# A change to a kernel

A Trainium2 kernel in raw Bass. Each change is traced through the code before it is run; then its result is given, and at the end why.

## The inputs

From the reference program:

~~~python
kernel_name = 'mk_flamingo_gated_d1_seqx_r4_5d6da5'
~~~

The reference program's inputs, by name, type and shape:

~~~text
x: float32 [4, 1024, 256]
ctx_1024: float32 [4, 154, 256]
g_xattn: float32 [1]
g_ffn: float32 [1]
L0_xattn_Wk: float32 [256, 256]
L0_xattn_Wv: float32 [256, 256]
L0_xattn_Wq: float32 [256, 256]
L0_xattn_Wo: float32 [256, 256]
L0_xattn_p_params: float32 [16, 9]
L0_ffn_gate_w: float32 [8, 256]
L0_ffn_correction_bias: float32 [8]
L0_ffn_Wg: float32 [8, 256, 128]
L0_ffn_Wu: float32 [8, 256, 128]
L0_ffn_Wd: float32 [8, 128, 256]
L0_ffn_Wg_s: float32 [256, 128]
L0_ffn_Wu_s: float32 [256, 128]
L0_ffn_Wd_s: float32 [128, 256]
~~~

## The kernel

This version passes the check below. Parts that the changes do not touch are left out, as marked.

~~~python
from contextlib import ExitStack
import concourse.bass as bass
import numpy as np
from concourse import mybir
F32 = mybir.dt.float32
F32R = mybir.dt.float32r
ALU = mybir.AluOpType
ACT = mybir.ActivationFunctionType
AX_X = mybir.AxisListType.X
P = 128
B, S, D = 4, 1024, 256
KL = 154
KPAD = 160
H, HD = 16, 16
DIST = 4
KM = P - DIST
K1 = KL - KM
E, I = 8, 128
NT = S // P
C = D // P
HALF = 512
NSTK = H // 2
PAIR = 2 * KL
NG = H // 4
# ... lines 25 to 29 left out
ROW = 64
KQ = 3 * HD
KS = KQ + 2
# ... lines 33 to 41 left out
def constants():
# ... lines 43 to 61 left out
    for name, n in (("lower4", 4), ("lower8", E)):
        a, b = np.divmod(np.arange(n * n)[None], n)
# ... lines 64 to 66 left out
def attention(nc, outer, ctx, x1, tg, t):
    def sb(name, shape, dt=F32, where=ctx):
        return where.enter_context(nc.sbuf_tensor(name, shape, dt))
    def sem(name):
        return outer.enter_context(nc.semaphore(name))
# ... lines 72 to 81 stand in the diff
    vb = sb("vb", [P, NG, 4, 32], where=outer)
    ex = sb("ex", [P, NEX, HALF], where=outer)
    raw = sb("raw", [P, NG, HALF], where=outer)
    dent = sb("dent", [P, H * HALF // P], where=outer)
    at = sb("at", [P, 2, HALF], where=outer)
# ... lines 87 to 89 left out
    xth, xtl = sb("xth", [P, C, HALF], F32R), sb("xtl", [P, C, HALF], F32R)
    qh, ql = sb("qh", [P, C, HALF], F32R), sb("ql", [P, C, HALF], F32R)
    kp = sb("kp", [P, C, KL])
    kh, kl = sb("kh", [P, C, KL], F32R), sb("kl", [P, C, KL], F32R)
    q_buf = {i: sb(f"qs{i}", [P, NSTK, HALF], F32R) for i in (0, 2)}
    d0 = [sb(f"d0{part}", [P, H, P], F32R) for part in ("h", "l")]
    d0s = [sb(f"d0s{part}", [P, H, 32], F32R) for part in ("h", "l")]
    d1 = [sb(f"d1{part}", [P, H, 32], F32R) for part in ("h", "l")]
# ... lines 98 to 108 left out
    idr = sb("idr", [P, P], F32R)
# ... lines 110 to 112 left out
    q_buf[1] = sb("qs1", [P, NSTK, HALF], F32R)
    k_buf = [sb(f"ks{i}", [P, NSTK, KL], F32R) for i in range(2)]
    k2 = sb("k2", [P, NSTK, P], F32R)
    vs = sb("vs", [P, D + 64])
    mx, nm = sb("mx", [P, TU, H]), sb("nm", [P, TU, 2 * H])
    mt = sb("mt", [2 * H, HALF], F32R)
    raw_first = sb("raw_first", [P, NG, HALF])
    raws = (raw_first, raw)
    wq = raw[:, 0, :].rearrange("p (c d) -> p c d", c=C)
    q_d = nc.dram_tensor("q_d", (NU, 2, P, C * HALF), F32).ap()
    k_d = nc.dram_tensor("k_d", (B, 2, P, C * KL), F32).ap()
# ... lines 124 to 134 stand in the diff
    xT_ps, xT_hi, work_free = sem("xT_ps"), sem("xT_hi"), sem("work_free")
    k_ps, kh_s, kl_s, v_ps = sem("k_ps"), sem("k_hi"), sem("k_lo"), sem("v_ps")
    q_ps, q_hi = sem("q_ps"), sem("q_hi")
    qd_out, kd_out = sem("q_stored"), sem("k_stored")
    qs_in, ks_in, ms_in = sem("qs_in"), sem("ks_in"), sem("ms_in")
    k2_s, v_s = sem("k2"), sem("v")
    sm_ps, mx_s = sem("scores_ps"), sem("mx")
    r_ps, relc_s, d_s = sem("rel_ps"), sem("relc"), sem("d")
    nmh_s, nm_s, mT_ps, mT_s = sem("nm_hi"), sem("nm"), sem("mT_ps"), sem("mT")
    st_ps, exp_s, pva_ps, pv_ps, raw_s = sem("sT_ps"), sem("exp"), sem("pva_ps"), sem("pv_ps"), sem("raw")
# ... lines 145 to 162 stand in the diff
        if u > 0:
            work_uses += [("y", u - 1, 0), ("y", u - 1, 1)]
    work_uses += [("y", NU - 1, 0), ("y", NU - 1, 1)]
    USE = {use: i for i, use in enumerate(work_uses)}
    def bank(*use):
        return W[USE[use] % 2]
    def freed(*use):
        return USE[use] + 1
# ... lines 171 to 173 left out
    def kept(u):
        return raws[u % 2]
    def qs(u):
        return q_buf[u % RQ]
# ... lines 178 to 184 stand in the diff
        eng.wait_ge(raw_s, NG * NU)
    def residual_done(eng):
        eng.wait_ge(work_free, len(work_uses))
    def sync(sp, load_weights):
        for dst, src in ((cst[:], t["cst"][:, 0:NKEPT]), (raw[:, 1, 0:P], t["cst"][:, NKEPT:NKEPT + P])):
            sp.dma_start(dst, src).then_inc(w_in, 16)
        sp.dma_start(x1[:, 0:TU, :], t["x"][0][:, 0:TU, :]).then_inc(x_first, 16)
        for dst, src in ((raw[:, 0, :], t["wq"].rearrange("p c d -> p (c d)")), (rel[:], t["rel"]), (gates[:], t["gates"])):
            sp.dma_start(dst, src).then_inc(w_in, 16)
        sp.dma_start(ctxb[:], t["ctx"][0]).then_inc(c_in, 16)
        sp.dma_start(wk[:], t["wk"]).then_inc(wk_in, 16)
        sp.dma_start(x1[:, TU:NT, :], t["x"][0][:, TU:NT, :]).then_inc(x_in[0], 16)
        sp.dma_start(wv[:], t["wv"]).then_inc(kv_in, 16)
        sp.dma_start(wo[:], t["wo"]).then_inc(kv_in, 16)
        def q_store(u, part):
            sp.dma_start(q_d[u, part], (qh, ql)[part][:].rearrange("p c n -> p (c n)").bitcast(F32)).then_inc(qd_out, 16)
# ... lines 201 to 235 stand in the diff
                sp.dma_start(kept(u)[32 * j + HD:32 * j + 32, 0:2, :], kept(u)[32 * j:32 * j + HD, 2:4, :]).then_inc(shift_in, 16)
        def reciprocals_out(u):
            sp.wait_ge(rden_s, u + 1)
            sp.dma_start(rden_d.rearrange("j (p n) -> (j p) n", p=32), dent[:]).then_inc(rden_out, 16)
        def reciprocals_in(u):
# ... lines 241 to 304 stand in the diff
        def rstd_of(u):
            pool.wait_ge(mv_s, TU * (u + 1))
            nc.gpsimd.tensor_tensor(veps[:], mv[:, :, 1], con("eps"), ALU.add).then_inc(veps_s, 1)
            pool.wait_ge(veps_s, u + 1)
            if u > 0:
# ... lines 310 to 316 stand in the diff
        def values(b):
            pool.wait_ge(work_free, freed("v", b))
            if b > 0:
                pool.wait_ge(pv_ps, NG * 2 * b)
            nc.gpsimd.tensor_copy(va[:, :, 0:HD], vs[:, 0:D].rearrange("p (h d) -> p h d", h=H)).then_inc(v_s, 1)
            strip = con("strip").unsqueeze(1).unsqueeze(3).broadcast_to([P, NG, 4, HD])
            nc.gpsimd.tensor_tensor(vb[:, :, :, 0:HD], strip,
                                    vs[:, D:D + 64].rearrange("p (g d) -> p g d", g=NG).unsqueeze(2)
                                    .broadcast_to([P, NG, 4, HD]), ALU.mult).then_inc(v_s, 1)
        def rotated(b):
            n = 5 * b
            pool.wait_ge(relc_s, b + 1)
            shape = [P, 2 * H, 4, DIST]
            rot = con("rot").rearrange("p (r d) -> p r d", r=4).unsqueeze(1).broadcast_to(shape)
            nc.gpsimd.tensor_tensor(rotc[:], relc[:].unsqueeze(2).broadcast_to(shape), rot, ALU.mult).then_inc(rel_step, 1)
            pool.wait_ge(rel_step, n + 1)
            nc.gpsimd.tensor_tensor(rotc[:, :, :, 0:2], rotc[:, :, :, 0:2], rotc[:, :, :, 2:4], ALU.add).then_inc(rel_step, 1)
            pool.wait_ge(rel_step, n + 2)
            nc.gpsimd.tensor_tensor(relr[:], rotc[:, :, :, 0], rotc[:, :, :, 1], ALU.add).then_inc(rel_step, 1)
            pool.wait_ge(rel_step, n + 3)
            nc.gpsimd.tensor_copy(relr_h[:], relr[:]).then_inc(rel_step, 1)
            pool.wait_ge(rel_step, n + 4)
# ... lines 339 to 345 stand in the diff
                    part[:, tile * H:(tile + 1) * H, :].unsqueeze(2).broadcast_to([P, H, width // 4, 4]),
                    con(band).rearrange("p (a r) -> p a r", r=4).unsqueeze(1).broadcast_to([P, H, width // 4, 4]),
                    ALU.mult).then_inc(d_s, 1)
            def masked(out, causal, width):
                nc.gpsimd.tensor_tensor(out[:], out[:], con(causal).unsqueeze(1).broadcast_to([P, H, width]),
                                        ALU.add).then_inc(d_s, 1)
            pool.wait_ge(rel_step, 5 * b + 5)
            banded(d1[0], relr_h, 1, "band1", 32)
            pool.wait_ge(d_s, NDS * b + 1)
            masked(d1[0], "causal1", 32)
            banded(d1[1], relr_l, 1, "band1", 32)
            banded(d0[0], relr_h, 0, "band0", P)
            pool.wait_ge(d_s, NDS * b + 4)
            masked(d0[0], "causal0", P)
            banded(d0[1], relr_l, 0, "band0", P)
            pool.wait_ge(d_s, NDS * b + 6)
            for part in range(2):
                nc.gpsimd.tensor_copy(d0s[part][:, :, 0:DIST], d0[part][:, :, KM:P]).then_inc(d_s, 1)
        def unit(u):
            b = u // 2
            ahead = u < NU - 2
            if u % 2 == 0 and u > 0:
# ... lines 368 to 381 stand in the diff
        rstd_of(2)
        for u in range(NU):
            unit(u)
        return lambda: divide(NU - 2), lambda: divide(NU - 1)
    def scalar(act):
        act.wait_ge(w_in, 5 * 16)
        nc.scalar.activation(tg[:], gates[:], ACT.Tanh).then_inc(g_set, 1)
        nc.scalar.copy(idr[:], raw[:, 1, 0:P]).then_inc(const_set, 1)
# ... lines 390 to 393 left out
        def k_hi(b):
            act.wait_ge(work_free, freed("k", b))
            if b > 0:
                act.wait_ge(kd_out, 32 * b)
            nc.scalar.copy(kh[:], kp[:]).then_inc(kh_s, 1)
# ... lines 399 to 403 left out
                    act.wait_ge(r_ps, u // 2 + 1)
            nc.scalar.copy(qh[:, m, :], bank("q", u, m)[:]).then_inc(q_hi, 1)
        def short_chunk(b, a):
# ... lines 407 to 419 stand in the diff
                act.wait_ge(at_s, 2 * (u - 1))
            nc.scalar.copy(kept(u)[:, g, :], OT[:]).then_inc(raw_s, 1)
        def exponential(u, i):
            group = NG * u + i // 5
            n = NI * u + i
            short = i % 5 == 4
            if short and group > 0:
# ... lines 427 to 436 stand in the diff
                exponential(u, i)
                if i in (0, 1) and u % 2 == 0 and u > 0:
                    short_chunk(u // 2, i)
# ... lines 440 to 443 left out
                if ahead and i in X_HI:
                    x_hi(u + 2, X_HI.index(i))
                if ahead and i == K_HI and u % 2 == 0:
# ... lines 447 to 463 stand in the diff
    def vector(dve):
        dve.wait_ge(pool_set, 2)
        nc.vector.memset(va[:, :, HD:HD + 1], 1.0)
# ... lines 467 to 479 stand in the diff
            if u > 0:
                dve.wait_ge(veps_s, u)
                dve.wait_ge(xn_s, TU * u)
            for i in range(TU):
                nc.vector.bn_aggr(mv[:, i, :], stats[:, i, :]).then_inc(mv_s, 1)
        def normalised(u):
            dve.wait_ge(rstd_s, u + 1)
            if u > 0:
                dve.wait_ge(xT_ps, 2 * u)
            for i in range(TU):
                nc.vector.tensor_scalar(xn[:, i, :], x1[:, TU * u + i, :], mv[:, i, 0:1], rstd[:, i:i + 1],
                                        ALU.subtract, ALU.mult).then_inc(xn_s, 1)
        def x_lo(u, c):
            dve.wait_ge(xT_hi, 2 * u + c + 1)
            nc.vector.tensor_tensor(xtl[:, c, :], bank("x", u, c)[:], xth[:, c, :], ALU.subtract).then_inc(work_free, 1)
        def q_lo(u, m):
# ... lines 496 to 498 left out
            nc.vector.tensor_tensor(ql[:, m, :], bank("q", u, m)[:], qh[:, m, :], ALU.subtract).then_inc(work_free, 1)
        def k_in(b):
            dve.wait_ge(k_ps, b + 1)
            if b > 0:
                dve.wait_ge(kl_s, b)
            nc.vector.tensor_scalar(kp[:], bank("k", b)[:, 0:C * KL].rearrange("p (c k) -> p c k", c=C),
                                    rel[:, 2 * DIST:], None, ALU.add).then_inc(work_free, 1)
        def k_lo(b):
            dve.wait_ge(kh_s, b + 1)
            if b > 0:
                dve.wait_ge(kd_out, 32 * b)
            nc.vector.tensor_tensor(kl[:], kp[:], kh[:], ALU.subtract).then_inc(kl_s, 1)
        def rel_out(b):
            dve.wait_ge(r_ps, b + 1)
            if b > 0:
                dve.wait_ge(rel_step, 5 * (b - 1) + 1)
            for tile in range(2):
                done = nc.vector.tensor_copy(
                    relc[:, tile * H:(tile + 1) * H, :].rearrange("p (s a) d -> p a s d", a=2),
                    bank("r", b)[:, tile * ROW:(tile + 1) * ROW].rearrange("p (a s d) -> p a s d", a=2, s=NSTK))
                if tile == 1:
                    done.then_inc(relc_s, 1)
            dve.wait_ge(relc_s, b + 1)
            nc.vector.nop().then_inc(work_free, 1)
        def v_in(b):
            dve.wait_ge(v_ps, b + 1)
            if b > 0:
                dve.wait_ge(v_s, 2 * b)
            nc.vector.tensor_copy(vs[:], bank("v", b)[:, 0:D + 64]).then_inc(work_free, 1)
        def maximum(u, f):
# ... lines 529 to 553 stand in the diff
        def reciprocals(u):
            dve.wait_ge(den_in, 16 * (u + 1))
            nc.vector.reciprocal(dent[:], dent[:]).then_inc(rden_s, 1)
        def residual(u, pr):
            dve.wait_ge(y_ps, 2 * u + pr + 1)
            tile = TU * u + 2 * pr
            xs = x1[:, tile:tile + 2, :]
            nc.vector.scalar_tensor_tensor(xs, bank("y", u, pr)[:].rearrange("p (t d) -> p t d", t=2), tg[:, 0:1], xs,
                                           ALU.mult, ALU.add).then_inc(work_free, 1)
        def unit(u):
            ahead = u < NU - 2
# ... lines 565 to 578 stand in the diff
                    reciprocals(u - 1)
                if i == RV_OUT and ahead:
                    if u % 2:
                        v_in(u // 2 + 1)
                    else:
                        rel_out(u // 2 + 1)
                if u < NU - 3 and i in STATS:
                    tile_stats(u + 3, (2 * STATS.index(i), 2 * STATS.index(i) + 1))
                    if i == STATS[1]:
                        norm_stats(u + 3)
# ... lines 589 to 594 left out
        dve.wait_ge(x_first, 16)
# ... lines 596 to 599 left out
        nc.vector.scalar_tensor_tensor(wql[:], wq, SCALE, wqh[:], ALU.mult, ALU.subtract).then_inc(wq_set, 1)
        normalised(0)
# ... lines 602 to 604 left out
        nc.vector.tensor_tensor(relm[:], reld[:].unsqueeze(1).broadcast_to([P, 8, DIST]),
                                con("block").unsqueeze(2).broadcast_to([P, 8, DIST]), ALU.mult).then_inc(rel_set, 1)
        dve.wait_ge(rel_set, 2)
        nc.vector.tensor_copy(relh[:], relm[:]).then_inc(rel_set, 1)
        dve.wait_ge(rel_set, 3)
# ... lines 610 to 637 stand in the diff
        def residuals(u):
            for pr in range(2):
                residual(u, pr)
        return lambda: reciprocals(NU - 1), lambda: residuals(NU - 2), lambda: residuals(NU - 1)
    def tensor(pe):
        pe.wait_ge(const_set, 1)
        pe.wait_ge(wq_set, 2)
        ident = idr[:].bitcast(F32)
        def work(*use):
            if USE[use] > 1:
                pe.wait_ge(work_free, USE[use] - 1)
            return bank(*use)
        def transposes(u, c):
            w = work("x", u, c)
            pe.wait_ge(xn_s, TU * (u + 1))
            for j in range(TU):
                last_one = nc.tensor.transpose(w[:, j * P:(j + 1) * P], xn[:, j, c * P:(c + 1) * P], ident)
            last_one.then_inc(xT_ps, 1)
        def keys(b):
            pe.wait_ge(c_in, 16 * (b + 1))
            w = work("k", b)
            for m in range(2):
                for c in range(C):
                    last_one = nc.tensor.matmul(w[:, m * KL:(m + 1) * KL], wk[:, c, m * P:(m + 1) * P], ctxb[:, c, 0:KL],
                                                start=(c == 0), stop=(c == C - 1))
            last_one.then_inc(k_ps, 1)
        def values_in(b):
# ... lines 665 to 668 left out
            for j in range(4):
                for c in range(C):
                    last_one = nc.tensor.matmul(w[32 * j:32 * j + 32, D:D + 64], ctxb[:, c, KM:KM + 32],
                                                wv[:, c, :].rearrange("p (g j d) -> p g j d", g=NG, j=4)[:, :, j, :],
                                                start=(c == 0), stop=(c == C - 1))
            last_one.then_inc(v_ps, 1)
        def queries(u, m, pieces=range(C)):
            for c in pieces:
                if c == 0:
                    pe.wait_ge(work_free, freed("x", u, 1))
                    work("q", u, m)
                w = bank("q", u, m)
                for k, (wa, xa) in enumerate(((wql, xth), (wqh, xtl), (wqh, xth))):
                    last_one = nc.tensor.matmul(w[:], wa[:, c, m * P:(m + 1) * P], xa[:, c, :],
                                                start=(c == 0 and k == 0), stop=(c == C - 1 and k == 2))
                if c == C - 1:
                    last_one.then_inc(q_ps, 1)
        def relative(b):
            u = 2 * b
            pe.wait_ge(work_free, freed("q", u, 1))
            w = work("r", b)
            for tile in range(2):
                for m in range(2):
                    for k, (qa, ra) in enumerate(((ql, relh), (qh, rell), (qh, relh))):
                        col = tile * ROW + m * 8 * DIST
                        last_one = nc.tensor.matmul(w[:, col:col + 8 * DIST], qa[:, m, tile * P:(tile + 1) * P],
                                                    ra[:].rearrange("p s d -> p (s d)"), start=(k == 0), stop=(k == 2))
            last_one.then_inc(r_ps, 1)
        def fill(u, f):
            h, b = u % 2, u // 2
            tile, sp = fill_of(h, f)
# ... lines 700 to 728 stand in the diff
            for j in range(TU):
                last_one = nc.tensor.transpose(w[0:32, j * P:(j + 1) * P], nm[:, j, :], ident)
            last_one.then_inc(mT_ps, 1)
        def added(out, keys, q, corrections):
            for part in corrections:
# ... lines 734 to 762 stand in the diff
                                            start=(k == 0), stop=(k == 1))
            if h == 0:
                heads = slice(4 * g, 4 * g + 4)
                added(out, P, slice(KM, P), [part[:, heads, :] for part in d0s])
                last_one = added(out, P, slice(P, 2 * P), [part[:, heads, :] for part in d1])
            last_one.then_inc(st_ps, 1)
        def values(u, g, short):
            n = NI * u + 5 * g
            pe.wait_ge(exp_s, n + 4 + short)
            if not short:
                if u > 0 or g > 0:
# ... lines 774 to 780 stand in the diff
                last_one.then_inc(pva_ps, 1)
            else:
                q0 = KM if u % 2 == 0 else 0
                nc.tensor.matmul(OT[:, q0:HALF], vb[:, g, :, :].rearrange("p j d -> p (j d)"),
                                 ex[:, (n + 4) % NEX, q0:HALF], start=False, stop=True, skip_group_check=True)\
                    .then_inc(pv_ps, 1)
        def project(u, pr):
            pe.wait_ge(at_s, 2 * (u + 1))
            if u == 0 and pr == 0:
                pe.wait_ge(kv_in, 2 * 16)
            w = work("y", u, pr)
            for k in range(2):
                j = 2 * pr + k
                for g in range(2):
                    last_one = nc.tensor.matmul(w[:, k * D:(k + 1) * D], at[:, g, j * P:(j + 1) * P], wo[:, g, :],
                                                start=(g == 0), stop=(g == 1))
            last_one.then_inc(y_ps, 1)
        def unit(u):
# ... lines 799 to 818 stand in the diff
                    if u % 2:
                        values_in(b + 1)
                    else:
                        relative(b + 1)
                if i == NFILL + 1 and u < NU - 1:
                    max_T(u + 1)
                if i in (18, 19) and 0 < u < NU - 1:
# ... lines 826 to 835 stand in the diff
            transposes(1, c)
        pe.wait_ge(kv_in, 2 * 16)
        values_in(0)
        for m in range(2):
            queries(1, m)
        for f in range(NFILL):
            fill(0, f)
# ... lines 843 to 852 left out
def experts(nc, ctx, x1, tg, t, out, attend):
    (attend_sync, attend_gpsimd, attend_scalar, attend_vector, attend_tensor, scores_done, exp_done, raw_done,
     residual_done) = attend
    def sb(name, shape, dt=F32):
        return ctx.enter_context(nc.sbuf_tensor(name, shape, dt))
    def sem(name):
        return ctx.enter_context(nc.semaphore(name))
# ... lines 860 to 877 left out
    rows = sb("rows", [32 + E, HALF])
# ... lines 879 to 891 left out
    R = 3
    sg = sb("sg", [P, R, HALF])
    hh, hl = sb("hh", [P, R, HALF], F32R), sb("hl", [P, R, HALF], F32R)
    def bank(name):
        return ctx.enter_context(nc.psum_tensor(name, [P, HALF], F32))
# ... lines 897 to 899 left out
    PU = [bank("pu0"), bank("pu1")]
    w_in, c_in = [sem(f"wx_in{e}") for e in range(NE1)], sem("const_in")
    w_hi, w_lo, gst_s, tab_s = sem("wx_hi"), sem("wx_lo"), sem("router_set"), sem("tables_set")
    stat_s, mv_s, veps_s, rstd_s, xn_s = sem("stat_b"), sem("mv_b"), sem("veps_b"), sem("rstd_b"), sem("xn_b")
    t_ps, t_hi, misc_free = sem("xT_ps_b"), sem("xT_hi_b"), sem("misc_free")
    gl_ps, lgT_s, lg_ps, sc_s = sem("router_ps"), sem("router_out"), sem("logits_ps"), sem("scores_set")
# ... lines 906 to 909 left out
    waited = sem("waited_b")
# ... lines 911 to 913 left out
    RG = 2
# ... lines 915 to 954 left out
    def _(pool):
# ... lines 956 to 960 left out
        def rstd_of(n):
            pool.wait_ge(mv_s, TB * (n + 1))
            nc.gpsimd.tensor_tensor(veps[:], mv[:, :, 1], con("eps"), ALU.add).then_inc(veps_s, 1)
            pool.wait_ge(veps_s, n + 1)
            nc.gpsimd.tensor_tensor(rstd[:], veps[:], con("mhalf"), ALU.pow).then_inc(rstd_s, 1)
# ... lines 966 to 1028 left out
    def _(dve):
# ... lines 1030 to 1041 left out
        def norm_stats(n):
            for i in range(TB):
                nc.vector.bn_stats(stats[:, i, :], x1[:, n * TB + i, :]).then_inc(stat_s, 1)
            dve.wait_ge(stat_s, TB * (n + 1))
            dve.nop().then_inc(waited, 1)
            for i in range(TB):
                nc.vector.bn_aggr(mv[:, i, :], stats[:, i, :]).then_inc(mv_s, 1)
        def normalised(n):
            dve.wait_ge(rstd_s, n + 1)
            dve.wait_ge(t_ps, 2 * n)
            for i in range(TB):
                nc.vector.tensor_scalar(xn[:, i, :], x1[:, n * TB + i, :], mv[:, i, 0:1], rstd[:, i:i + 1],
                                        ALU.subtract, ALU.mult).then_inc(xn_s, 1)
        def x_lo(n, slot, chunks=range(C)):
            for c in chunks:
                dve.wait_ge(t_hi, 2 * n + c + 1)
                nc.vector.tensor_tensor(xl[:, slot, c, :], PM[:], xh[:, slot, c, :], ALU.subtract).then_inc(misc_free, 1)
# ... lines 1059 to 1062 left out
        def routing(n, part):
            at = [0 if part == 0 else 8]
# ... lines 1065 to 1106 left out
        def product(k, i):
# ... lines 1108 to 1110 left out
            done = nc.vector.tensor_tensor(sg[:, i % R, :], PU[i % RG][:], sg[:, i % R, :], ALU.mult)
# ... lines 1112 to 1169 left out
    def _(pe):
# ... lines 1171 to 1178 left out
        def transposes(n, chunks=range(C)):
            for c in chunks:
                pe.wait_ge(misc_free, 4 * n + c + 1)
                if c == 0:
                    pe.wait_ge(xn_s, TB * (n + 1))
                for j in range(TB):
                    last = nc.tensor.transpose(PM[:, j * P:(j + 1) * P], xn[:, j, c * P:(c + 1) * P], ident)
                last.then_inc(t_ps, 1)
# ... lines 1187 to 1219 left out
        def down(k, i):
# ... lines 1221 to 1225 left out
            for j in range(TB):
                q = slice(j * P, (j + 1) * P)
                y = PY[j // 2][:, (j % 2) * D:(j % 2 + 1) * D]
                for s, (ha, wa) in enumerate(split3((hh, hl), (wxh, wxl))):
                    last = nc.tensor.matmul(y, ha[:, i % R, q], wa[:, e, 2 * C * I:XW],
                                            start=(e == 0 and s == 0 and j % 2 == 0), stop=(e == NE1 - 1 and s == 2),
                                            skip_group_check=True)
# ... lines 1233 to 1261 left out
def program(nc, t, out):
    with ExitStack() as outer:
        x1 = outer.enter_context(nc.sbuf_tensor("x1", [P, B * NT, D], F32))
# ... lines 1265 to 1268 left out
def kernel(x, ctx_1024, g_xattn, g_ffn, L0_xattn_Wk, L0_xattn_Wv, L0_xattn_Wq, L0_xattn_Wo, L0_xattn_p_params,
# ... lines 1270 to 1273 left out
    def rows(w):
# ... lines 1275 to 1282 left out
    for at, many, one in ((0, L0_ffn_Wg, L0_ffn_Wg_s), (C * I, L0_ffn_Wu, L0_ffn_Wu_s)):
# ... lines 1284 to 1310 left out
~~~

## The check

Each version is built for the chip and then run in the instruction-level simulator with its race detector on. The run must end, and the outputs must be finite and agree with the reference within bounds. A version can fail by a data race, a semaphore race, a deadlock, NaN or inf, wrong values, a read of memory that it has not written, or a refusal by the build. The simulator fills memory that was never written with NaN and refuses most reads of bytes that still belong to an earlier tile.

## Change 1, to the kernel above

~~~diff
--- before.py
+++ after.py
@@ -72,10 +72,10 @@
     TU = NT // 2
     NU = 2 * B
     NI = 20
-    NEV = 3 * NG
     NFILL = TU * NSTK // 2
     NEX = 9
     RQ = 3
+    RM = 3
     gates = sb("gates", [P, 2], where=outer)
     wo = sb("wo", [P, 2, D], where=outer)
     va = sb("va", [P, H, 32], where=outer)
@@ -124,11 +124,11 @@
     den_d = nc.dram_tensor("den_d", (4, NG * HALF), F32).ap()
     rden_d = nc.dram_tensor("rden_d", (4, NG * HALF), F32).ap()
     W = [ctx.enter_context(nc.psum_tensor(f"work{i}", [P, HALF], F32)) for i in range(2)]
-    SM = ctx.enter_context(nc.psum_tensor("smax", [P, 2, HALF], F32))
-    ST = ctx.enter_context(nc.psum_tensor("sT", [P, 3, HALF], F32))
+    SM = ctx.enter_context(nc.psum_tensor("smax", [P, 3, HALF], F32))
+    ST = ctx.enter_context(nc.psum_tensor("sT", [P, 2, HALF], F32))
     OT = ctx.enter_context(nc.psum_tensor("oT", [P, HALF], F32))
     x_in, w_in, c_in = [sem(f"x_in{i}") for i in range(B)], sem("w_in"), sem("ctx_in")
-    wk_in, kv_in, x_first, fill_in = sem("wk_in"), sem("wv_wo_in"), sem("x_first_half_in"), sem("fill_in")
+    wk_in, kv_in, x_first, zero_s = sem("wk_in"), sem("wv_wo_in"), sem("x_first_half_in"), sem("q_zeroed")
     const_set, pool_set, wq_set, rel_set = sem("const_set"), sem("pool_set"), sem("wq_set"), sem("rel_set")
     rel_step, g_set = sem("rel_step"), sem("g_set")
     stat_s, mv_s, veps_s, rstd_s, xn_s = sem("stat"), sem("mv"), sem("veps"), sem("rstd"), sem("xn")
@@ -145,18 +145,20 @@
     shift_in, den_out, den_in, rden_s, rden_out, rden_in = sem("shift_in"), sem("den_out"), sem("den_in"), sem("rden"), sem("rden_out"), sem("rden_in")
     at_s, y_ps = sem("at"), sem("y_ps")
     NDS = 8
-    XN_AT, X_PE, X_HI, X_LO = 0, (1, 2), (2, 3), (3, 4)
-    K_PE, K_IN, K_HI, K_LO = 0, 1, 2, 3
+    XN_AT, X_PE, X_HI, X_LO = 15, 1, (1, 2), (2, 3)
+    K_PE, K_IN, K_HI, K_LO = 2, 3, 4, 5
     Q_PE, Q_HI, Q_LO = (4, 5, 6, 7), (6, 8), (7, 9)
-    RV_PE, RV_OUT, RECIP, STATS = 10, 11, 9, (13, 14)
-    work_uses = [("x", 0, 0), ("x", 0, 1), ("q", 0, 0), ("q", 0, 1), ("k", 0), ("r", 0), ("x", 1, 0), ("x", 1, 1),
+    RV_PE, RV_OUT, RECIP, STATS = 11, 12, 10, (12, 13)
+    work_uses = [("x", 0, 0), ("x", 0, 1), ("k", 0), ("q", 0, 0), ("q", 0, 1), ("r", 0), ("x", 1, 0), ("x", 1, 1),
                  ("v", 0), ("q", 1, 0), ("q", 1, 1), ("m", 0)]
     for u in range(NU):
         ahead = u < NU - 2
+        if ahead:
+            work_uses += [("x", u + 2, 0), ("x", u + 2, 1)]
         if ahead and u % 2 == 0:
             work_uses.append(("k", u // 2 + 1))
         if ahead:
-            work_uses += [("x", u + 2, 0), ("x", u + 2, 1), ("q", u + 2, 0), ("q", u + 2, 1)]
+            work_uses += [("q", u + 2, 0), ("q", u + 2, 1)]
             work_uses.append(("v", u // 2 + 1) if u % 2 else ("r", u // 2 + 1))
         if u < NU - 1:
             work_uses.append(("m", u + 1))
@@ -178,7 +180,7 @@
     def ks(b):
         return k_buf[b % 2]
     def scores_done(eng):
-        eng.wait_ge(st_ps, NEV * NU)
+        eng.wait_ge(st_ps, NI * NU)
     def exp_done(eng):
         eng.wait_ge(exp_s, NI * NU)
     def raw_done(eng):
@@ -201,35 +203,32 @@
         def q_stack(u):
             sp.wait_ge(qd_out, 32 * (u + 1))
             if u > 2:
-                sp.wait_ge(st_ps, NEV * (u - 2))
+                sp.wait_ge(st_ps, NI * (u - 2))
+            elif u > 0:
+                sp.wait_ge(zero_s, u)
             for r in range(3):
                 rows = q_d[u, r % 2].rearrange("(s d) (a n) -> a d s n", d=HD, a=2)
                 for a in range(2):
                     at_row = ROW * a + HD * r
                     sp.dma_start(qs(u)[at_row:at_row + HD, :, :].bitcast(F32), rows[a]).then_inc(qs_in, 16)
-        def k_stack(b):
+        def k_store(b):
             sp.wait_ge(kh_s, b + 1)
             sp.dma_start(k_d[b, 0], kh[:].rearrange("p c k -> p (c k)").bitcast(F32)).then_inc(kd_out, 16)
             sp.wait_ge(kl_s, b + 1)
             sp.dma_start(k_d[b, 1], kl[:].rearrange("p c k -> p (c k)").bitcast(F32)).then_inc(kd_out, 16)
+        def k_stack(b):
             sp.wait_ge(kd_out, 32 * (b + 1))
             if b > 1:
-                sp.wait_ge(st_ps, NEV * 2 * (b - 1))
+                sp.wait_ge(st_ps, NI * 2 * (b - 1))
             for r in range(3):
                 rows = k_d[b, r // 2].rearrange("(s d) (a k) -> a d s k", d=HD, a=2)
                 for a in range(2):
                     at_row = ROW * a + HD * r
                     sp.dma_start(ks(b)[at_row:at_row + HD, :, :].bitcast(F32), rows[a]).then_inc(ks_in, 16)
-        def m_stack(u):
-            sp.wait_ge(mT_s, u + 1)
-            for a in range(2):
-                for part in range(2):
-                    at_row = ROW * a + KQ + part
-                    sp.dma_start(qs(u)[at_row:at_row + 1, :, :].bitcast(F32),
-                                 mt[H * part + a:H * (part + 1):2, :].bitcast(F32)).then_inc(ms_in, 16)
         def divisors_out(u):
             sp.wait_ge(raw_s, NG * (u + 1))
             sp.dma_start(den_d.rearrange("j (g n) -> j g n", g=NG), kept(u)[HD::32, :, :]).then_inc(den_out, 16)
+        def divisors_in(u):
             sp.wait_ge(den_out, 16 * (u + 1))
             sp.dma_start(dent[:], den_d.rearrange("j (p n) -> (j p) n", p=32)).then_inc(den_in, 16)
             for j in range(4):
@@ -241,64 +240,67 @@
             sp.wait_ge(rden_out, 16 * (u + 1))
             if u > 0:
                 sp.wait_ge(y_ps, 2 * u)
-            sp.dma_start(at[:].rearrange("p g n -> p (g n)"),
-                         rden_d.rearrange("j (k n) -> j k n", k=2).unsqueeze(2).broadcast_to([4, 2, HD, 2 * HALF]))\
-                .then_inc(rden_in, 16)
+            for j in range(4):
+                for k in range(2):
+                    sp.dma_start(at[32 * j + HD * k:32 * j + HD * (k + 1), :, :].rearrange("p g n -> p (g n)"),
+                                 rden_d[j:j + 1, 2 * k * HALF:2 * (k + 1) * HALF].broadcast_to([HD, 2 * HALF]))\
+                        .then_inc(rden_in, 16)
         def unit(u):
             ahead = u < NU - 2
             if ahead and u % 2 == 0:
+                k_store(u // 2 + 1)
+            if u > 0:
+                divisors_out(u - 1)
+            if ahead and u % 2 == 0:
                 k_stack(u // 2 + 1)
             if u > 0:
-                divisors_out(u - 1)
-                reciprocals_out(u - 1)
+                divisors_in(u - 1)
             if ahead:
                 sp.wait_ge(q_hi, 2 * (u + 3))
                 q_store(u + 2, 0)
+                sp.wait_ge(work_free, freed("q", u + 2, 1))
+                q_store(u + 2, 1)
+            if u > 0:
+                reciprocals_out(u - 1)
+            if ahead:
+                q_stack(u + 2)
             if u > 0:
                 reciprocals_in(u - 1)
-            if ahead:
-                sp.wait_ge(work_free, freed("q", u + 2, 1))
-                q_store(u + 2, 1)
-                q_stack(u + 2)
             if u % 2 and u < NU - 3:
                 sp.wait_ge(v_ps, u // 2 + 2)
                 sp.dma_start(ctxb[:], t["ctx"][u // 2 + 2]).then_inc(c_in, 16)
-            if u < NU - 1:
-                m_stack(u + 1)
             if u == NU - 2:
                 sp.wait_ge(qs_in, 6 * 16 * NU)
                 load_weights()
+        sp.wait_ge(x_in[0], 16)
+        sp.dma_start(x1[:, NT:2 * NT, :], t["x"][1]).then_inc(x_in[1], 16)
+        k_store(0)
         sp.wait_ge(q_hi, 2)
         q_store(0, 0)
         sp.wait_ge(work_free, freed("q", 0, 1))
         q_store(0, 1)
+        sp.wait_ge(pool_set, 7)
+        k_stack(0)
         q_stack(0)
-        sp.wait_ge(pool_set, 6)
-        k_stack(0)
-        zeros = k2[0:ROW - KS, :, :].rearrange("p s k -> p (s k)").bitcast(F32)
-        for i in range(RQ):
-            for a in range(2):
-                sp.dma_start(q_buf[i][ROW * a + KS:ROW * (a + 1), :, :].rearrange("p s n -> p (s n)").bitcast(F32)
-                             .rearrange("p (r k) -> p r k", r=4),
-                             zeros.unsqueeze(1).broadcast_to([ROW - KS, 4, NSTK * P])).then_inc(fill_in, 16)
-        for i in range(1, B):
-            sp.dma_start(x1[:, i * NT:(i + 1) * NT, :], t["x"][i]).then_inc(x_in[i], 16)
         sp.wait_ge(v_ps, 1)
         sp.dma_start(ctxb[:], t["ctx"][1]).then_inc(c_in, 16)
         sp.wait_ge(work_free, freed("q", 1, 1))
         q_store(1, 0)
         q_store(1, 1)
         q_stack(1)
-        m_stack(0)
+        for i in range(2, B):
+            sp.dma_start(x1[:, i * NT:(i + 1) * NT, :], t["x"][i]).then_inc(x_in[i], 16)
         for u in range(NU):
             unit(u)
         divisors_out(NU - 1)
+        divisors_in(NU - 1)
         reciprocals_out(NU - 1)
         reciprocals_in(NU - 1)
     def gpsimd(pool):
         nc.gpsimd.memset(va[:], 0.0).then_inc(pool_set, 1)
         nc.gpsimd.memset(vb[:], 0.0).then_inc(pool_set, 1)
         nc.gpsimd.memset(k2[:].bitcast(F32), 0.0).then_inc(pool_set, 1)
+        nc.gpsimd.memset(q_buf[0][:].bitcast(F32), 0.0).then_inc(pool_set, 1)
         for part, rest in zip(d0s, (NEG, 0.0)):
             nc.gpsimd.memset(part[:].bitcast(F32), rest).then_inc(pool_set, 1)
         pool.wait_ge(w_in, 5 * 16)
@@ -310,7 +312,7 @@
                 pool.wait_ge(xn_s, TU * u)
             nc.gpsimd.tensor_tensor(rstd[:], veps[:], con("mhalf"), ALU.pow).then_inc(rstd_s, 1)
         def divide(u):
-            pool.wait_ge(rden_in, 16 * (u + 1))
+            pool.wait_ge(rden_in, 128 * (u + 1))
             pool.wait_ge(shift_in, 64 * (u + 1))
             for g in range(2):
                 nc.gpsimd.tensor_tensor(at[:, g, :], kept(u)[:, g, :], at[:, g, :], ALU.mult).then_inc(at_s, 1)
@@ -339,7 +341,7 @@
             nc.gpsimd.tensor_tensor(relr_l[:], relr[:], relr_h[:], ALU.subtract).then_inc(rel_step, 1)
         def near(b):
             if b > 0:
-                pool.wait_ge(st_ps, NEV * (2 * b - 1))
+                pool.wait_ge(st_ps, NI * (2 * b - 1))
             def banded(out, part, tile, band, width):
                 nc.gpsimd.tensor_tensor(
                     out[:].rearrange("p h (a r) -> p h a r", r=4),
@@ -368,14 +370,18 @@
                 values(b)
             if u % 2 and ahead:
                 near(b + 1)
+            if u < NU - 3:
+                rstd_of(u + 3)
             if 0 < u < NU - 1:
                 divide(u - 1)
             if u % 2 == 0 and ahead:
                 rotated(b + 1)
-            if u < NU - 3:
-                rstd_of(u + 3)
+        def zeroed(i):
+            nc.gpsimd.memset(q_buf[i][:].bitcast(F32), 0.0).then_inc(zero_s, 1)
         rstd_of(0)
+        zeroed(1)
         rstd_of(1)
+        zeroed(2)
         rotated(0)
         near(0)
         values(0)
@@ -407,13 +413,20 @@
             rows = slice(ROW * a, ROW * a + KS)
             if a == 0:
                 act.wait_ge(ks_in, 6 * 16 * (b + 1))
+                act.wait_ge(pool_set, 7)
                 if b > 0:
-                    act.wait_ge(st_ps, NEV * 2 * b)
-                else:
-                    act.wait_ge(fill_in, 2 * RQ * 16)
+                    act.wait_ge(st_ps, NI * 2 * b)
             for par in range(2):
                 q = 32 * (2 * par + a)
                 nc.scalar.copy(k2[rows, par::2, q:q + K1], ks(b)[rows, par::2, KM:KL]).then_inc(k2_s, 1)
+        def m_stack(u):
+            act.wait_ge(mT_s, u + 1)
+            if u > 2:
+                act.wait_ge(st_ps, NI * (u - 2))
+            for a in range(2):
+                at_row = ROW * a + KQ
+                act.dma_start(qs(u)[at_row:at_row + 2, :, :].bitcast(F32), mt[H * a:H * (a + 1), :].bitcast(F32))\
+                    .then_inc(ms_in, 16)
         def raw_out(u, g):
             act.wait_ge(pv_ps, NG * u + g + 1)
             if u > 1:
@@ -427,10 +440,10 @@
                 act.wait_ge(pva_ps, group)
             elif i % 5 == 0 and group > 1:
                 act.wait_ge(pv_ps, group - 1)
-            act.wait_ge(st_ps, 3 * group + i % 5 // 2 + 1)
+            act.wait_ge(st_ps, n + 1)
             rows = P if short else KM
             q0 = KM if u % 2 == 0 and short else 0
-            nc.scalar.activation(ex[0:rows, n % NEX, q0:HALF], ST[0:rows, n % 3, q0:HALF], ACT.Exp).then_inc(exp_s, 1)
+            nc.scalar.activation(ex[0:rows, n % NEX, q0:HALF], ST[0:rows, n % 2, q0:HALF], ACT.Exp).then_inc(exp_s, 1)
         def unit(u):
             ahead = u < NU - 2
             for i in range(NI):
@@ -447,17 +460,20 @@
                     k_hi(u // 2 + 1)
                 if ahead and i in Q_HI:
                     q_out(u + 2, Q_HI.index(i))
+                if i == NFILL + 2 and u < NU - 1:
+                    m_stack(u + 1)
         for c in range(C):
             x_hi(0, c)
+        k_hi(0)
         for m in range(2):
             q_out(0, m)
-        k_hi(0)
         for c in range(C):
             x_hi(1, c)
         for m in range(2):
             q_out(1, m)
         for a in range(2):
             short_chunk(0, a)
+        m_stack(0)
         for u in range(NU):
             unit(u)
         return lambda: raw_out(NU - 1, 3)
@@ -467,13 +483,14 @@
         for j in range(4):
             last_one = nc.vector.memset(vb[32 * j:32 * j + K1, :, j, HD:HD + 1], 1.0)
         for buf in k_buf:
-            for a in range(2):
-                last_one = nc.vector.memset(buf[ROW * a + 32:ROW * (a + 1), :, :].bitcast(F32), 1.0)
+            last_one = nc.vector.memset(buf[:].bitcast(F32), 1.0)
         last_one.then_inc(pool_set, 1)
         def tile_stats(u, tiles=range(TU)):
             for i in tiles:
                 if i == 0 and u > 0:
                     dve.wait_ge(mv_s, TU * u)
+                    if u % 2 == 0:
+                        dve.wait_ge(x_in[u // 2], 16)
                 nc.vector.bn_stats(stats[:, i, :], x1[:, TU * u + i, :]).then_inc(stat_s, 1)
         def norm_stats(u):
             dve.wait_ge(stat_s, TU * (u + 1))
@@ -529,25 +546,29 @@
             h = u % 2
             tile, sp = fill_of(h, f)
             keys = P if h == 0 and tile == 0 else KL
-            dve.wait_ge(sm_ps, NFILL * u + f + 1)
-            if f == 0 and u > 0:
-                dve.wait_ge(nm_s, u)
-            nc.vector.reduce_max(mx[:, tile, 4 * sp:4 * sp + 4].rearrange("p (s a) -> p a s", a=2),
-                                 SM[:, :, 0:PAIR].rearrange("p a (s k) -> p a s k", s=2)[:, :, :, 0:keys],
-                                 AX_X).then_inc(mx_s, 1)
+            for a in range(2):
+                n = 2 * (NFILL * u + f) + a
+                dve.wait_ge(sm_ps, n + 1)
+                if f == 0 and a == 0 and u > 0:
+                    dve.wait_ge(nm_s, u)
+                nc.vector.reduce_max(mx[:, tile, a * NSTK + 2 * sp:a * NSTK + 2 * sp + 2],
+                                     SM[:, n % RM, 0:PAIR].rearrange("p (s k) -> p s k", s=2)[:, :, 0:keys],
+                                     AX_X).then_inc(mx_s, 1)
         def minus_max(u):
-            dve.wait_ge(mx_s, NFILL * (u + 1))
+            dve.wait_ge(mx_s, 2 * NFILL * (u + 1))
             if u > 0:
                 dve.wait_ge(mT_ps, u)
-            nc.vector.scalar_tensor_tensor(nm[:, :, 0:H].bitcast(F32R), mx[:], -2.0, mx[:], ALU.mult, ALU.add)\
+            parts = nm[:].rearrange("p t (a r s) -> p t a r s", a=2, r=2)
+            largest = mx[:].rearrange("p t (a s) -> p t a s", a=2)
+            nc.vector.scalar_tensor_tensor(parts[:, :, :, 0, :].bitcast(F32R), largest, -2.0, largest, ALU.mult, ALU.add)\
                 .then_inc(nmh_s, 1)
             dve.wait_ge(nmh_s, u + 1)
-            nc.vector.scalar_tensor_tensor(nm[:, :, H:2 * H], mx[:], -1.0, nm[:, :, 0:H],
+            nc.vector.scalar_tensor_tensor(parts[:, :, :, 1, :], largest, -1.0, parts[:, :, :, 0, :],
                                            ALU.mult, ALU.subtract).then_inc(nm_s, 1)
         def max_out(u):
             dve.wait_ge(mT_ps, u + 1)
             if u > 0:
-                dve.wait_ge(ms_in, 64 * u)
+                dve.wait_ge(ms_in, 32 * u)
             nc.vector.tensor_copy(mt[:], bank("m", u)[0:32, :]).then_inc(mT_s, 1)
             dve.wait_ge(mT_s, u + 1)
             nc.vector.nop().then_inc(work_free, 1)
@@ -565,14 +586,14 @@
             for i in range(NI):
                 if u < NU - 1 and i < NFILL:
                     maximum(u + 1, i)
-                if ahead and i == XN_AT:
-                    normalised(u + 2)
+                if u < NU - 3 and i == XN_AT:
+                    normalised(u + 3)
+                if ahead and i in X_LO:
+                    x_lo(u + 2, X_LO.index(i))
                 if ahead and i == K_IN and u % 2 == 0:
                     k_in(u // 2 + 1)
                 if ahead and i == K_LO and u % 2 == 0:
                     k_lo(u // 2 + 1)
-                if ahead and i in X_LO:
-                    x_lo(u + 2, X_LO.index(i))
                 if ahead and i in Q_LO:
                     q_lo(u + 2, Q_LO.index(i))
                 if i == RECIP and u > 0:
@@ -610,28 +631,28 @@
         nc.vector.tensor_tensor(rell[:], relm[:], relh[:], ALU.subtract).then_inc(rel_set, 1)
         for c in range(C):
             x_lo(0, c)
+        k_in(0)
         dve.wait_ge(x_in[0], 16)
         tile_stats(1)
         norm_stats(1)
+        k_lo(0)
         for m in range(2):
             q_lo(0, m)
-        k_in(0)
+        rel_out(0)
         normalised(1)
-        k_lo(0)
-        rel_out(0)
         for c in range(C):
             x_lo(1, c)
         v_in(0)
         for m in range(2):
             q_lo(1, m)
-        for i in range(1, B):
-            dve.wait_ge(x_in[i], 16)
-        tile_stats(2)
-        norm_stats(2)
         for f in range(NFILL):
             maximum(0, f)
+            if f in (5, 7):
+                tile_stats(2, (f - 5, f - 4))
         minus_max(0)
         max_out(0)
+        norm_stats(2)
+        normalised(2)
         dve.wait_ge(g_set, 1)
         for u in range(NU):
             unit(u)
@@ -700,29 +721,31 @@
             if f == 0:
                 pe.wait_ge(qs_in, 6 * 16 * (u + 1))
                 pe.wait_ge(ks_in, 6 * 16 * (b + 1))
-            if u > 0 or f > 0:
-                pe.wait_ge(mx_s, NFILL * u + f)
-            edge = tile if h == 0 else 2
+            n = 2 * (NFILL * u + f)
+            if n > 1:
+                pe.wait_ge(mx_s, n - 1)
+            edge = min(tile, 2) if h == 0 else 2
             keys = P if edge == 0 else KL
-            for s in (2 * sp, 2 * sp + 1):
+            if edge < 2 and f % 4 == 0:
+                pe.wait_ge(d_s, NDS * b + (NDS if edge == 0 else 3))
+            out = [SM[:, (n + a) % RM, 0:PAIR].rearrange("p (s k) -> p s k", s=2) for a in range(2)]
+            for s in range(2):
                 for a in range(2):
                     rows = slice(ROW * a, ROW * a + KQ)
-                    last_one = nc.tensor.matmul(SM[:, a, s % 2 * KL:s % 2 * KL + keys], qs(u)[rows, s, tile * P:(tile + 1) * P],
-                                                ks(b)[rows, s, 0:keys], start=True, stop=True)
-            if edge < 2:
-                if f % 4 == 0:
-                    pe.wait_ge(d_s, NDS * b + (NDS if edge == 0 else 3))
-                for a in range(2):
-                    both = SM[:, a, 0:PAIR].rearrange("p (s k) -> p s k", s=2)
-                    heads = slice(4 * sp + a, 4 * sp + 4, 2)
-                    for part in range(2):
-                        if edge == 0:
-                            last_one = nc.tensor.matmul(both[:, :, 0:P], idr[:], d0[part][:, heads, :], start=False, stop=True,
-                                                        skip_group_check=True)
-                        else:
-                            last_one = nc.tensor.matmul(both[:, :, KM:KL], idr[:], d1[part][:, heads, 0:K1], start=False,
-                                                        stop=True, skip_group_check=True)
-            last_one.then_inc(sm_ps, 1)
+                    done = nc.tensor.matmul(out[a][:, s, 0:keys], qs(u)[rows, 2 * sp + s, tile * P:(tile + 1) * P],
+                                            ks(b)[rows, 2 * sp + s, 0:keys], start=True, stop=True)
+                    if s == 1 and edge == 2:
+                        done.then_inc(sm_ps, 1)
+            for a in range(2) if edge < 2 else ():
+                heads = slice(4 * sp + a, 4 * sp + 4, 2)
+                for part in range(2):
+                    if edge == 0:
+                        done = nc.tensor.matmul(out[a][:, :, 0:P], idr[:], d0[part][:, heads, :], start=False, stop=True,
+                                                skip_group_check=True)
+                    else:
+                        done = nc.tensor.matmul(out[a][:, :, KM:KL], idr[:], d1[part][:, heads, 0:K1], start=False,
+                                                stop=True, skip_group_check=True)
+                done.then_inc(sm_ps, 1)
         def max_T(u):
             w = work("m", u)
             pe.wait_ge(nm_s, u + 1)
@@ -734,29 +757,27 @@
                 last = nc.tensor.matmul(out[0:keys, q], part, idr[:, q.start % P:(q.stop - 1) % P + 1], start=False,
                                         stop=True, skip_group_check=True)
             return last
-        def score_pair(u, s):
-            n = NI * u + 5 * (s // 2) + 2 * (s % 2)
+        def score_head(u, i):
+            n = NI * u + i
+            g, j = divmod(i, 5)
             h, b = u % 2, u // 2
             if n > 1:
                 pe.wait_ge(exp_s, n - 1)
-            if s == 0:
-                pe.wait_ge(ms_in, 64 * (u + 1))
-                pe.wait_ge(fill_in, 2 * RQ * 16)
-            for a in range(2):
-                rows = slice(ROW * a, ROW * a + KS)
-                last_one = nc.tensor.matmul(ST[0:KM, (n + a) % 3, :], ks(b)[rows, s, 0:KM], qs(u)[rows, s, :],
-                                            start=True, stop=True)
+            if i == 0:
+                pe.wait_ge(ms_in, 32 * (u + 1))
+            s, a = divmod(4 * g + j, 2)
+            rows = slice(ROW * a, ROW * a + KS)
+            last_one = nc.tensor.matmul(ST[0:KM, n % 2, :], ks(b)[rows, s, 0:KM], qs(u)[rows, s, :], start=True, stop=True)
             if h == 0:
-                for a in range(2):
-                    last_one = added(ST[:, (n + a) % 3, :], KM, slice(0, P), [part[:, 2 * s + a, 0:KM] for part in d0])
+                last_one = added(ST[:, n % 2, :], KM, slice(0, P), [part[:, 4 * g + j, 0:KM] for part in d0])
             last_one.then_inc(st_ps, 1)
         def score_short(u, g):
             n = NI * u + 5 * g + 4
             h, b = u % 2, u // 2
-            pe.wait_ge(exp_s, n - 2)
+            pe.wait_ge(exp_s, n - 1)
             if h == 0 and g == 0:
                 pe.wait_ge(k2_s, 4 * (b + 1))
-            out = ST[:, n % 3, :]
+            out = ST[:, n % 2, :]
             q0 = KM if h == 0 else 0
             for k in range(2):
                 last_one = nc.tensor.matmul(out[:, q0:HALF], k2[:, 2 * g + k, :], qs(u)[:, 2 * g + k, q0:HALF],
@@ -774,7 +795,7 @@
                     pe.wait_ge(raw_s, NG * u + g)
                 if u % 2 == 0 and g == 0:
                     pe.wait_ge(v_s, 2 * (u // 2 + 1))
-                    pe.wait_ge(pool_set, 6)
+                    pe.wait_ge(pool_set, 7)
                 for j in range(4):
                     last_one = nc.tensor.matmul(OT[32 * j:32 * j + 32, :], va[0:KM, 4 * g + j, :],
                                                 ex[0:KM, (n + j) % NEX, :], start=True, stop=True)
@@ -799,20 +820,24 @@
             b = u // 2
             ahead = u < NU - 2
             for i in range(NI):
-                if i % 5 in (0, 2):
-                    score_pair(u, 2 * (i // 5) + i % 5 // 2)
-                elif i % 5 == 4:
+                if i == 0 and u < NU - 1:
+                    fill(u + 1, 0)
+                    if ahead:
+                        transposes(u + 2, 0)
+                if i % 5 < 4:
+                    score_head(u, i)
+                else:
                     score_short(u, i // 5)
                 if i in (1, 3) and u > 0:
                     values(u - 1, NG - 1, i // 2)
                 if i > 5 and i % 5 in (1, 3):
                     values(u, i // 5 - 1, i % 5 // 2)
-                if u < NU - 1 and i < NFILL:
+                if u < NU - 1 and 0 < i < NFILL:
                     fill(u + 1, i)
                 if ahead and i == K_PE and u % 2 == 0:
                     keys(b + 1)
-                if ahead and i in X_PE:
-                    transposes(u + 2, X_PE.index(i))
+                if ahead and i == X_PE:
+                    transposes(u + 2, 1)
                 if ahead and i in Q_PE:
                     queries(u + 2, Q_PE.index(i) // 2, (Q_PE.index(i) % 2,))
                 if ahead and i == RV_PE:
@@ -826,10 +851,10 @@
                     project(u - 1, i - 18)
         for c in range(C):
             transposes(0, c)
+        pe.wait_ge(wk_in, 16)
+        keys(0)
         for m in range(2):
             queries(0, m)
-        pe.wait_ge(wk_in, 16)
-        keys(0)
         pe.wait_ge(rel_set, 4)
         relative(0)
         for c in range(C):
~~~

### Trace

1. Hunks in order.
- Constants: `NEV` removed, `RM = 3`; `SM` 3 banks, `ST` 2; `fill_in` becomes `zero_s`; new step positions, `work_uses` reordered.
- Sync: `st_ps` counted in `NI`; `k_store`, `divisors_in` split off; `m_stack` leaves; `reciprocals_in` becomes 8 DMAs; zero-fill DMAs removed; `x_in` loads moved; `pool_set` 7.
- Pool: memset of `q_buf[0]`, `zeroed(1)`, `zeroed(2)`, `rden_in` 128, `rstd_of` earlier.
- Scalar: `m_stack` with 2 DMAs, `exponential` on `ST[n % 2]`.
- Vector: whole `k_buf` memset, `x_in` wait in `tile_stats`, `maximum` per `a`, new `nm` layout, `normalised(u + 3)` at i=15.
- Tensor: `fill` on `SM[(n + a) % RM]`, `edge`, `score_head`, reordered unit and prologue.

2. PSUM: W 2 + SM 3 + ST 2 + OT 1 = 8 banks, the same total as before.

3. Does each engine follow `work_uses`? Prologue PE: x0, x0, k0, q0, q0, r0, x1, x1, v0, q1, q1, m0. DVE releases: `x_lo(0)` twice, `k_in(0)`, `q_lo(0)` twice, `rel_out(0)`, `x_lo(1)`, `v_in(0)`, `q_lo(1)`, `max_out(0)`. Unit PE: x at i=0 and 1, k at 2, q at 4 and 6, r/v at 11, m at 17. DVE: `x_lo` 2, 3, `k_in` 3 (after `x_lo` in the body), `q_lo` 7, 9, r/v 12. All match the list.

4. Cycle test in unit u. PE `keys` at i=2 needs `x_lo(.,0)`, which needs ACT `x_hi` at i=1, behind `exponential(u,1)` and PE `score_head(u,1)`; all come earlier. DVE reaches i=2 after `maximum(u+1,2)`, which needs `fill(u+1,2)`; PE issues that before `keys`. `queries` at i=4 needs DVE i=3, after `fill(u+1,3)`. `transposes(u+2,0)` needs `normalised(u+2)`, issued in unit u−1 or the prologue. No cycle among these.

5. `pool_set`: Pool adds 1+1+1+1+2 = 6 and DVE 1, total 7, in agreement with the old 5+1 = 6. DVE's `wait_ge(pool_set, 2)`: its own increment comes later, so value 2 is still `va` and `vb`. `k_stack(0)` and `q_stack(0)` follow `sp.wait_ge(pool_set, 7)`, which orders them after the `k_buf` and `q_buf[0]` memsets. `q_stack(1)`, `q_stack(2)` wait `zero_s` 1, 2.

6. Counts. `st_ps` now rises 20 per unit, so `exponential` waits n+1. `score_head` n writes `ST[n % 2]` after `exp_s >= n - 1`, the exponential of n−2; n=159 needs 158. `ms_in` 2×16 = 32 per unit; `rden_in` 8×16 = 128. `mx_s` 32 per unit.

7. SM ring. Fill at n writes slots n%3 and (n+1)%3, last read by maxima n−3 and n−2; `mx_s >= n - 1` covers both. At n=0 slots 0, 1; at n=2 slots 2, 0 need `mx_s >= 1`. DVE may still read slot (n−1)%3, another bank. With `edge == 2`, increments come a=0 then a=1, and the Trainium skill ("TensorE: Matmul & The Clock Gate") states that matmuls complete in program order, so count n+1 means bank a=0 is finished.

8. Accumulation in `fill`. s=0 and s=1 both use `start=True` in one bank, and the corrections add with `start=False` onto both; the old order per bank was s even, s odd, corrections, identical in effect on the written-bits to the version whose output agreed. By the Trainium skill ("PSUM — Partial Sum Buffer") the second start clears the bank's bits, so the s=0 half is overwritten by the correction; that changes only `mx`, a shift that the softmax division cancels, and the new code leaves this value unchanged. `edge = min(tile, 2)`: tile 3 formerly skipped corrections too; now it also increments correctly.

9. Layouts. `mx` index a·8+s holds head 2s+a. `nm` becomes (a, r, s), so `mt` row 16a+8r+s. `m_stack` copies 16 partitions × 512 to 2 partitions × 8 × 512: 8192 elements each side, row (r, s) to partition 48+r, stack s. The DMA is DRAM-free SBUF to SBUF with partitions in dim 0 on both sides. `reciprocals_in`: partition 32j+16k.. gets `rden_d[j]` columns 1024k.., matching the old (j, k, HD) order. `k_buf` memset: rows 48, 49 hold 1.0, other rows overwritten by `k_stack`.

10. DMA semaphores shared in flight. The Trainium skill ("DMA: Bandwidth & Descriptors") warns that a wait on a shared semaphore can be met by a later DMA's increments. `qs_in`: PE waits 96(u+1) at `fill(u,0)`. Is `q_stack(u+1)` held until that wait passes? Prologue: `q_stack(1)` follows `work_free >= freed("q",1,1)`, which needs `queries(1,1)` on PE, issued before `fill(0,0)`. So `q_stack(1)` may be issued before PE's wait on 96 is met. However `q_stack(1)` waits `qd_out >= 64` after long chains, and this relation also existed in the old order (`q_stack(0)`, later `q_stack(1)`, same PE place), with no wait on `qs_in` on SP in either. New difference: none in structure. Later units: `q_stack(u+2)` needs `queries(u+2)` at i=7, after `fill(u+1,0)`'s wait, which closes it.

11. `kd_out`/`qd_out`: `k_store(1)` needs `kh_s >= 2`, whose `k_hi` waits `kd_out >= 32`. `ks_in`: `k_stack(1)` follows `keys(1)`, after `fill(0,0)` waited 96. `ms_in`: `m_stack(u+1)` waits `mT_s`, and `max_out(u+1)` waited `ms_in >= 32(u+1)`. `den_out`: `divisors_in` waits each round.

12. `m_stack(u)` writes rows 48–49 of `qs(u)`. Against `zeroed(1)`: chain `zero_s` → `q_stack(1)` → `qs_in` → `fill` → maxima → `mT_s`. Against earlier readers: `st_ps >= NI * (u - 2)`. `fill` reads only rows 0..47. `score_short` reads all 128 rows, zeros from the memsets, after `score_head(u,0)` waited `ms_in`.

13. `divisors_in(u)` writes `dent`, last read by the `reciprocals_out(u-1)` DMA; `reciprocals_in(u-1)` waited `rden_out` earlier on SP. `reciprocals_in(u)` waits `y_ps >= 2u`, from PE i=18, 19 of unit u... `project(u-1)` in unit u, while SP issues it in unit u+1; `q_stack(u+3)` precedes it, so no PE stall.

14. Statistics. `tile_stats(2)` waits `mv_s >= 8` and `x_in[1]`; unit 1 `tile_stats(4)` waits `x_in[2]`, unit 3 `x_in[3]`. `tile_stats(1)` keeps `x_in[0]`. `normalised(u+3)` at 15 needs `rstd_of(u+3)`, now ahead of `divide`, behind `near(b+1)` (`st_ps >= NI*u` for odd u) and `values(b)`; both are met early. `xT_ps >= 2(u+3)` was reached at PE i=1. Prologue `normalised(2)` needs `rstd_of(2)` after `near(0)`, `values(0)`, all met. `divide(u-1)` feeds `project` at 18; `rotated` follows it without blocking PE in that unit.

15. Weighing. No certain fault appears; counts, rings and layouts agree. The remaining exposure is the prologue sharing of `qs_in` in step 10 and lines left out. The riskiest new access is the ACT-issued `m_stack` write into `qs(u)`, closed by `act.wait_ge(mT_s, u + 1)` with `act.wait_ge(st_ps, NI * (u - 2))`. The forecast is a pass.

Verdict before the run: it passes the check (chance of passing: 62 in 100).

### Result

The version passed the check. It also gave the right result on a Trainium2 chip.

## Why change 1 passed

A near version failed with a data race:

~~~text
RaceCondition: Single-core race (core 0)
WRITE(raw_first) without proper synchronization with prior op READ(raw_first) that updates den_out to 16, but this WRITE only waited on den_out >= 0. Both are SDMA packets (numbered per (queue, engine) ring, over the whole run, in the order their producers registered them): prior is packets on HWDGE queue of SP (qSPDynamicHW) engines 0,1,2,3 (#55 on engine 0); current is packets on HWDGE queue of SP (qSPDynamicHW) engines 0,1,2,3,4,5,6,7,8,9,10,11,12,13,14,15 (#57 on engine 0): the two DMAs spray these bytes over their engines differently (or the simulator does not know which engine moves whic [cut]
[cut]
~~~

From that version to this one:

~~~diff
--- before.py
+++ after.py
@@ -229,9 +229,9 @@
             sp.wait_ge(raw_s, NG * (u + 1))
             sp.dma_start(den_d.rearrange("j (g n) -> j g n", g=NG), kept(u)[HD::32, :, :]).then_inc(den_out, 16)
-            for j in range(4):
-                sp.dma_start(kept(u)[32 * j + HD:32 * j + 32, 0:2, :], kept(u)[32 * j:32 * j + HD, 2:4, :]).then_inc(shift_in, 16)
         def divisors_in(u):
             sp.wait_ge(den_out, 16 * (u + 1))
             sp.dma_start(dent[:], den_d.rearrange("j (p n) -> (j p) n", p=32)).then_inc(den_in, 16)
+            for j in range(4):
+                sp.dma_start(kept(u)[32 * j + HD:32 * j + 32, 0:2, :], kept(u)[32 * j:32 * j + HD, 2:4, :]).then_inc(shift_in, 16)
         def reciprocals_out(u):
             sp.wait_ge(rden_s, u + 1)
~~~

The most fragile place was the split of `divisors_out` into two functions. The store `sp.dma_start(den_d.rearrange(...), kept(u)[HD::32, :, :])` reads partitions 16, 48, 80 and 112 of `kept(u)`. The four shift DMAs write `kept(u)[32 * j + HD:32 * j + 32, 0:2, :]`, whose first partitions are those same four, in groups 0 and 1. The line that orders them is `sp.wait_ge(den_out, 16 * (u + 1))`. The kernel before the change had it ahead of the shifts, and this version keeps the shifts behind it in `divisors_in`.

The near version left the shifts directly after the store, with no wait between them. Its message fits u = 0, where `kept(0)` is `raw_first`. The read that "updates den_out to 16" is the store, and the write that "only waited on den_out >= 0" is one of the shifts, the only DMAs that the diff moves.

The rule comes from the Trainium skill ("DMA: Bandwidth & Descriptors"): nothing orders DMAs across the 16 engines, and for two DMAs that spray the shared bytes over their engines differently, as the message says of these, the ordering is a wait on the completion semaphore. The page's engine count also matches the message: 4 partitions give engines 0 to 3, and 16 partitions give all sixteen. On a chip, a shift could overwrite divisors before the store had read them (not run).

The trace in hindsight. The pass was forecast without examining the deciding pair. Step 13 checked `divisors_in` only for its write of `dent`, step 11 treated `den_out` as a count, and step 15 named `m_stack` as riskiest.

Step 6: n=159 is `score_short`, not `score_head`; 158 holds.
Step 9, "other rows overwritten by `k_stack`": it writes 0–47 and 64–111; 48–63 and 112–127 keep 1.0.
Step 12, "only rows 0..47": `fill` also reads 64–111, and `m_stack` also writes 112–113; they stay disjoint.
Step 13, `y_ps >= 2u` "from PE i=18, 19 of unit u": the guard `0 < u < NU - 1` leaves out u = 7, so `project(6)` is not issued in unit 7.

Steps 8 and 10 leaned on the old code. The checker reported no `qs_in` race in the prologue.

To carry over. When a function of DMAs is split or reordered, list for each DMA the SBUF partitions it reads and writes, and check that a DMA overwriting what an earlier DMA reads still stands behind the wait on that earlier DMA's full completion count; a shared issuing queue gives no such order when the two DMAs spray those bytes over their engines differently.
